# Middle stage PSUM layout: a seven-bank work ring, with the router logits and the position sums sharing the eighth bank

A Trainium2 kernel in raw Bass, reviewed for correctness before it was run.

## The reference

~~~python
import numpy as np
import jax
import jax.numpy as jnp
def _softmax(x, axis=-1):
    return jax.nn.softmax(x, axis=axis)
def _gelu(x):
    return jax.nn.gelu(x, approximate=True)
def _silu(x):
    return jax.nn.silu(x)
def _sigmoid(x):
    return jax.nn.sigmoid(x)
def _layernorm(x, axis=-1, eps=1e-05):
    m = jnp.mean(x, axis=axis, keepdims=True)
    v = jnp.var(x, axis=axis, keepdims=True)
    return (x - m) / jnp.sqrt(v + eps)
def _scatter_add(tgt, idx, src, axis=0):
    return tgt.at[idx].add(src)
def _segment_sum(src, seg, n):
    return jax.ops.segment_sum(src, seg, n)
kernel_name = 'mk_conv_attn_hybrid_d2_conv_nchw512_r4_80571e'
def setup_inputs(seed: int=0):
    np.random.seed(seed)
    _w = jnp.asarray
    def _rec_inputs():
        import jax
        import jax.numpy as jnp
        _gk = jax.random.key(seed)
        x = -0.0002928 + 1 * jax.random.normal(jax.random.fold_in(_gk, 1), (8, 128, 32, 32), jnp.float32)
        return x
    x = _rec_inputs()
    def _L0_conv_setup():
        import jax, jax.numpy as jnp
        import numpy as np
        NUM_HEADS = 8
        HEAD_DIM = 16
        SCALE = HEAD_DIM ** (-0.5)
        key = jax.random.key(seed)
        k_x, k_wp, k_bp, k_wo, k_bo = jax.random.split(key, 5)
        C = 128
        inner = NUM_HEADS * HEAD_DIM
        return {'x': jax.random.normal(k_x, (8, C, 32, 32), dtype=jnp.float32), 'w_proj': jax.random.normal(k_wp, (C, 3 * inner), dtype=jnp.float32) * C ** (-0.5), 'b_proj': jax.random.normal(k_bp, (3 * inner,), dtype=jnp.float32) * 0.02, 'w_out': jax.random.normal(k_wo, (inner, C), dtype=jnp.float32) * inner ** (-0.5), 'b_out': jax.random.normal(k_bo, (C,), dtype=jnp.float32) * 0.02}
    _L0_conv_all = _L0_conv_setup()
    _L0_conv_in = {k: v for k, v in _L0_conv_all.items() if k in ('w_proj', 'b_proj', 'w_out', 'b_out')}
    del _L0_conv_all
    def _L1_attn_setup():
        import jax, jax.numpy as jnp
        import numpy as np
        Q_THRESH = 0.25
        K_THRESH = 0.25
        V_THRESH = 0.3
        MASK_THRESH = 0.1
        NEG_INF = -1000000000.0
        def _spike(u, threshold):
            return (u >= threshold).astype(u.dtype)
        key = jax.random.key(seed)
        k1, k2, k3, k4 = jax.random.split(key, 4)
        B, L, D = (4, 1024, 128)
        x_seq = jax.random.normal(k1, (B, L, D), dtype=jnp.float32)
        Wq = jax.random.normal(k2, (D, D), dtype=jnp.float32) / np.sqrt(D)
        Wk = jax.random.normal(k3, (D, D), dtype=jnp.float32) / np.sqrt(D)
        Wv = jax.random.normal(k4, (D, D), dtype=jnp.float32) / np.sqrt(D)
        return {'x_seq': x_seq, 'Wq': Wq, 'Wk': Wk, 'Wv': Wv}
    _L1_attn_all = _L1_attn_setup()
    _L1_attn_in = {k: v for k, v in _L1_attn_all.items() if k in ('Wq', 'Wk', 'Wv')}
    del _L1_attn_all
    def _L1_ffn_setup():
        import jax, jax.numpy as jnp
        import numpy as np
        E, D, H = (8, 128, 512)
        B, N = (8, 128)
        key = jax.random.key(seed)
        ks = jax.random.split(key, 4)
        def init(k, shape, fan_in):
            return jax.random.normal(k, shape, jnp.float32) * (1.0 / np.sqrt(fan_in))
        return {'x': jax.random.normal(ks[0], (B, N, D), jnp.float32), 'Wr': init(ks[1], (D, E), D), 'br': jnp.zeros((E,), jnp.float32), 'W1': init(ks[2], (E, D, H), D), 'b1': jnp.zeros((E, H), jnp.float32), 'W2': init(ks[3], (E, H, D), H), 'b2': jnp.zeros((E, D), jnp.float32)}
    _L1_ffn_all = _L1_ffn_setup()
    _L1_ffn_in = {k: v for k, v in _L1_ffn_all.items() if k in ('Wr', 'br', 'W1', 'b1', 'W2', 'b2')}
    del _L1_ffn_all
    return {'x': x, 'L0_conv_w_proj': _L0_conv_in['w_proj'], 'L0_conv_b_proj': _L0_conv_in['b_proj'], 'L0_conv_w_out': _L0_conv_in['w_out'], 'L0_conv_b_out': _L0_conv_in['b_out'], 'L1_attn_Wq': _L1_attn_in['Wq'], 'L1_attn_Wk': _L1_attn_in['Wk'], 'L1_attn_Wv': _L1_attn_in['Wv'], 'L1_ffn_Wr': _L1_ffn_in['Wr'], 'L1_ffn_br': _L1_ffn_in['br'], 'L1_ffn_W1': _L1_ffn_in['W1'], 'L1_ffn_b1': _L1_ffn_in['b1'], 'L1_ffn_W2': _L1_ffn_in['W2'], 'L1_ffn_b2': _L1_ffn_in['b2']}
def reference(x, L0_conv_w_proj, L0_conv_b_proj, L0_conv_w_out, L0_conv_b_out, L1_attn_Wq, L1_attn_Wk, L1_attn_Wv, L1_ffn_Wr, L1_ffn_br, L1_ffn_W1, L1_ffn_b1, L1_ffn_W2, L1_ffn_b2):
    import jax
    import jax.numpy as jnp
    def _L0_conv_ref(x, w_proj, b_proj, w_out, b_out):
        import jax, jax.numpy as jnp
        import numpy as np
        NUM_HEADS = 8
        HEAD_DIM = 16
        SCALE = HEAD_DIM ** (-0.5)
        B, C, H, W = x.shape
        N = H * W
        tokens = x.reshape(B, C, N).transpose(0, 2, 1)
        qkv = (tokens @ w_proj + b_proj).reshape(B, N, NUM_HEADS, 3 * HEAD_DIM)
        q, k, v = jnp.split(qkv, 3, axis=-1)
        attn = jnp.einsum('bihd,bjhd->bijh', q, k) * SCALE
        attn = jax.nn.softmax(attn, axis=2)
        res = jnp.einsum('bijh,bjhd->bihd', attn, v).reshape(B, N, NUM_HEADS * HEAD_DIM)
        out = res @ w_out + b_out + tokens
        return out.transpose(0, 2, 1).reshape(B, C, H, W)
    def _L1_attn_ref(x_seq, Wq, Wk, Wv):
        import jax, jax.numpy as jnp
        import numpy as np
        Q_THRESH = 0.25
        K_THRESH = 0.25
        V_THRESH = 0.3
        MASK_THRESH = 0.1
        NEG_INF = -1000000000.0
        def _spike(u, threshold):
            return (u >= threshold).astype(u.dtype)
        B, L, D = x_seq.shape
        u_q = jnp.einsum('bld,ed->ble', x_seq, Wq)
        u_k = jnp.einsum('bld,ed->ble', x_seq, Wk)
        u_v = jnp.einsum('bld,ed->ble', x_seq, Wv)
        s_q = _spike(u_q, Q_THRESH)
        s_k = _spike(u_k, K_THRESH)
        s_v = _spike(u_v, V_THRESH)
        score = jnp.einsum('bld,bmd->blm', s_q, s_k)
        causal = jnp.triu(jnp.ones((L, L), dtype=bool), k=1)
        score = jnp.where(causal, NEG_INF, score)
        router_mask = (score > MASK_THRESH).astype(x_seq.dtype)
        out_spike = jnp.einsum('blm,bmd->bld', router_mask, s_v)
        return out_spike
    def _L1_ffn_ref(x, Wr, br, W1, b1, W2, b2):
        import jax, jax.numpy as jnp
        import numpy as np
        E, D, H = (8, 128, 512)
        B, N = (8, 128)
        b, n, d = x.shape
        xt = x.reshape(-1, d)
        route_prob = jax.nn.softmax(xt.astype(jnp.float32) @ Wr + br, axis=-1)
        routes = jnp.argmax(route_prob, axis=-1)
        p_max = jnp.max(route_prob, axis=-1)
        def expert_step(acc, inp):
            w1, bb1, w2, bb2, e = inp
            h = jax.nn.gelu(xt @ w1 + bb1, approximate=False)
            y = h @ w2 + bb2
            return (acc + y * (routes == e)[:, None].astype(y.dtype), None)
        out, _ = jax.lax.scan(expert_step, jnp.zeros_like(xt), (W1, b1, W2, b2, jnp.arange(E)))
        out = out * (p_max / jax.lax.stop_gradient(p_max))[:, None]
        return out.reshape(b, n, d)
    def _gn(v, G=32, eps=1e-05):
        B_, C_, H_, W_ = v.shape
        g = v.reshape(B_, G, C_ // G, H_, W_)
        m = jnp.mean(g, axis=(2, 3, 4), keepdims=True)
        s = jnp.var(g, axis=(2, 3, 4), keepdims=True)
        return ((g - m) / jnp.sqrt(s + eps)).reshape(v.shape)
    def _ln_c(v, eps=1e-06):
        m = jnp.mean(v, axis=1, keepdims=True)
        s = jnp.var(v, axis=1, keepdims=True)
        return (v - m) / jnp.sqrt(s + eps)
    def _ln_t(v, eps=1e-05):
        m = jnp.mean(v, axis=-1, keepdims=True)
        s = jnp.var(v, axis=-1, keepdims=True)
        return (v - m) / jnp.sqrt(s + eps)
    def _to_tokens(v):
        B_, C_, H_, W_ = v.shape
        return v.reshape(B_, C_, H_ * W_).transpose(0, 2, 1)
    def _from_tokens(t, like):
        B_, C_, H_, W_ = like.shape
        return t.transpose(0, 2, 1).reshape(B_, C_, H_, W_)
    x = _L0_conv_ref(x, L0_conv_w_proj, L0_conv_b_proj, L0_conv_w_out, L0_conv_b_out)
    t = _to_tokens(x)
    t = t + _L1_attn_ref(_ln_t(t), L1_attn_Wq, L1_attn_Wk, L1_attn_Wv)
    t = t + _L1_ffn_ref(_ln_t(t), L1_ffn_Wr, L1_ffn_br, L1_ffn_W1, L1_ffn_b1, L1_ffn_W2, L1_ffn_b2)
    x = _from_tokens(t, x)
    return x
_drawn_inputs = setup_inputs
def setup_inputs(seed=0):
    import zlib
    import numpy as np
    out = dict(_drawn_inputs(seed))
    spreads = {'L1_ffn_br': (0.0, 0.8), 'L1_ffn_b1': (0.0, 2.0), 'L1_ffn_b2': (0.0, 2.0)}
    factors = {'L1_ffn_Wr': 8.0, 'L1_ffn_W1': 8.0, 'L1_ffn_W2': 8.0}
    for name, (base, spread) in spreads.items():
        noise = np.random.default_rng([zlib.crc32(name.encode()), seed]).standard_normal(out[name].shape)
        drawn = base * np.exp(spread * noise) if base else spread * noise
        out[name] = jnp.asarray(drawn.astype(out[name].dtype))
    for name, factor in factors.items():
        out[name] = (out[name] * factor).astype(out[name].dtype)
    return out
~~~

## The kernel before

This version passed the check below.

Parts that the change does not touch are left out, as marked.

~~~python
import concourse.bass as bass
from concourse import mybir
from contextlib import ExitStack
F32 = mybir.dt.float32
BF16 = mybir.dt.bfloat16
I32 = mybir.dt.int32
U32 = mybir.dt.uint32
ALU = mybir.AluOpType
ACT = mybir.ActivationFunctionType
AX = mybir.AxisListType
B, C, N = 8, 128, 1024
HEADS, DH = 8, 16
G = 2
HG = HEADS // G
GROWS = HG * DH
P = 128
KT = N // P
HALF = N // 2
TILES = B * KT
QK_SCALE = DH ** -0.5
Q_THRESH, K_THRESH, V_THRESH, MASK_THRESH = 0.25, 0.25, 0.3, 0.1
LN_EPS = 1e-5
E, HID = 8, 512
HC = HID // P
PARTS = 3
RUN_A = (0, 0, 3)
RUNS_B = [(0, 1, 2), (0, 2, 1)]
A, BB = 0, 64
RUN_ROWS = DH * 3
MROWS = 2
STEPS = UNITS = B * G
QB = HG * KT // 2
STACK_BUFS, TWIN_BUFS = 3, 2
STACK_DMAS, TWIN_DMAS = 9, 6
LEAD_DMAS = 4
BLOCKS = 2 * KT
S_BANKS, M_BANKS = 4, 3
S_KINDS = ("score", "proj", "v", "bias", "back", "mturn", "out")
M_KINDS = ("max", "oturn")
PROBS = 4
COPY_AT = (KT, 0)
AHEAD_FIRST, AHEAD_MAX = 22, 26
OUTS = 4
ROUNDS = ((0, 4), (1, 5), (2, 0), (3, 1), (4, 2), (5, 3))
# ... lines 45 to 65 left out
def job_order():
# ... lines 67 to 70 left out
    for t in range(STEPS * BLOCKS):
        maxima = min(2, 2 * UNITS * QB - m)
        put(10 * t, "block", (t // BLOCKS, t % BLOCKS, m, maxima))
        put(10 * t + 12, "pv", (t // BLOCKS, t % BLOCKS))
# ... lines 75 to 117 left out
ORDER = job_order()
USES = [use for job in ORDER for use in begun_by(job)]
S_USE = {use: n for n, use in enumerate(u for u in USES if u[0] in S_KINDS)}
M_USE = {use: n for n, use in enumerate(u for u in USES if u[0] in M_KINDS)}
# ... lines 122 to 130 left out
FILL = fill_counts()
# ... lines 132 to 144 left out
def attention_kernel(nc, sb, psum, sem, x, w_proj, b_proj, w_out, b_out, t_all, mv, ident, identb, parts_dram,
# ... lines 146 to 154 left out
    b_sum = sb("b_sum", [P, 1], F32)
    full = [[sb(f"full{s}{h}", [P, HALF], F32) for h in range(2)] for s in range(2)]
    rest = sb("rest", [P, HALF], F32)
    parts = [sb(f"parts{s}", [P, PARTS, N], BF16) for s in range(2)]
    stack_q = [sb(f"stack_q{i}", [P, 2, HG, HALF], BF16) for i in range(STACK_BUFS)]
    stack_k = [sb(f"stack_k{i}", [P, HG, N], BF16) for i in range(STACK_BUFS)]
    twin_q = [sb(f"twin_q{i}", [RUN_ROWS, 2, HG, HALF], BF16) for i in range(TWIN_BUFS)]
    twin_k = [sb(f"twin_k{i}", [RUN_ROWS, HG, HALF], BF16) for i in range(TWIN_BUFS)]
    v_sb = [sb(f"v_sb{i}", [P, KT, HEADS, 32], F32) for i in range(2)]
    probs = sb("probs", [P, PROBS, HG, HALF], F32)
    neg_half = [sb(f"neg_half{i}", [P, 2, QB], F32) for i in range(2)]
    neg_max = [sb(f"neg_max{i}", [P, QB], F32) for i in range(2)]
    m_parts = [sb(f"m_parts{i}", [P, MROWS, QB], BF16) for i in range(2)]
    m_rows = [sb(f"m_rows{i}", [MROWS * QB, P], BF16) for i in range(2)]
    o_sb = sb("o_sb", [P, 2, HALF], F32)
    inv = [sb(f"inv{i}", [P, KT // 2, HG], F32) for i in range(2)]
    o_t = sb("o_t", [P, KT, C], F32)
    o_n = sb("o_n", [P, 2, HALF], F32)
    stats = sb("stats_a", [P, KT, 6], F32)
    scratch = sb("scratch", [P, 1], F32)
    ring = [psum(f"ring{i}", [P, HALF], F32) for i in range(S_BANKS)]
    slot = [psum(f"slot{i}", [P, HALF], F32) for i in range(M_BANKS)]
    acc = psum("acc", [P, HALF], F32)
    s_w = sem("s_w")
    s_b = [sem(f"s_b{i}") for i in range(2)]
# ... lines 180 to 210 left out
    N_CONST = 4
    PARTS_DMAS = 2 * G
    PUT_DMAS = (2, 3, 2)
# ... lines 214 to 223 left out
    def block_parts(n):
        s, half = proj_place(n)
        cols = slice(half * HALF, (half + 1) * HALF)
        return full[s][half], [parts[s][:, c if s == 0 else PARTS - 1 - c, cols] for c in range(PARTS)]
    RUNS_AT_A = [(A, *RUN_A)]
    RUNS_AT_B = [(BB, *RUNS_B[0]), (BB + 2 * DH, *RUNS_B[1])]
    RUNS_TWIN = [(0, *RUNS_B[0]), (2 * DH, *RUNS_B[1])]
    def load_q(eng, dst, b, g, runs, halves, done):
        for row, cq, _, n in runs:
            for half in halves:
                eng.dma_start(dst[row:row + n * DH, half, :, :],
                              parts_dram[b % 2, 0, g, cq:cq + n].rearrange("c (d h) n -> (c d) h n", d=DH)
                              [:, :, half * HALF:(half + 1) * HALF]).then_inc(done, 16)
    def load_k(eng, dst, b, g, runs, done, keys=N):
        for row, _, ck, n in runs:
# ... lines 239 to 241 left out
    with nc.Block() as block:
        @block.sync
        def _(sp):
# ... lines 245 to 261 left out
            def load_twin(u):
                i, b, g = u % TWIN_BUFS, u // G, u % G
                if u >= TWIN_BUFS:
                    wait_filled(sp, ("max", (2 * QB * (u - TWIN_BUFS + 1) - 1, 0)))
                load_k(sp, twin_k[i], b, g, RUNS_TWIN, s_twin[i], HALF)
                load_q(sp, twin_q[i], b, g, RUNS_TWIN, (0, 1), s_twin[i])
            def put_max_rows(q):
# ... lines 269 to 287 left out
            put(0, 1, 0, 1, 2, slice(0, N), s_put[0])
            put(0, 0, 0, 0, 2, slice(0, HALF), s_put[0])
            sp.wait_ge(s_put[0], 16 * PUT_DMAS[0])
            load_k(sp, stack_k[0], 0, 0, RUNS_AT_B, s_lead)
            load_k(sp, twin_k[0], 0, 0, RUNS_TWIN, s_lead, HALF)
            sp.wait_ge(s_early, 8)
            put(0, 0, 0, 0, 2, slice(HALF, N), s_put[1])
            sp.wait_ge(s_split, 4)
            put(0, 1, 0, 0, 1, slice(0, N), s_put[1])
# ... lines 297 to 397 left out
        def _(pe):
# ... lines 399 to 415 left out
            def maximum(out, m, half):
# ... lines 417 to 419 left out
                if half:
                    rows = slice(BB, BB + RUN_ROWS)
                    return pe.matmul(out[:, :], stack_q[u % STACK_BUFS][rows, qhalf, h, cols],
                                     stack_k[u % STACK_BUFS][rows, h, HALF:N], start=True, stop=True)
                return pe.matmul(out[:, :], twin_q[u % TWIN_BUFS][:, qhalf, h, cols],
                                 twin_k[u % TWIN_BUFS][:, h, :], start=True, stop=True)
# ... lines 426 to 471 left out
            for job in ORDER:
# ... lines 473 to 492 left out
                elif kind == "proj":
# ... lines 494 to 497 left out
                    if b == 0:
                        pe.wait_ge(s_perm, 1 if s else 2)
                    pe.matmul(out[:, :], w_qk[s][:, :], xp[b % 2][:, half * HALF:(half + 1) * HALF],
                              start=True, stop=True).then_inc(s_fill[0], 1)
                elif kind == "v":
                    b, half = args
                    w_v = w_all[:, :].rearrange("c (h t d) -> c h t d", t=3, d=DH)[:, :, 2, :]
                    for k in range(KT // 2):
                        tok = half * HALF + k * P
                        mm = pe.matmul(out[:, k * P:(k + 1) * P].rearrange("p (h d) -> p h d", d=DH),
                                       xp[b % 2][:, tok:tok + P], w_v, start=True, stop=True)
# ... lines 509 to 524 left out
                elif kind == "out":
# ... lines 526 to 529 left out
                    for q in range(2):
                        tok = (2 * k + q) * P
                        dst = out[:, q * C:(q + 1) * C]
                        pe.matmul(dst, o_n[:, k // 2, tok % HALF:tok % HALF + P], w_o[:, :], start=True, stop=False)
                        mm = pe.matmul(dst, xr[:, tok:tok + P], ident[:, :], start=False, stop=True)
                    mm.then_inc(s_fill[0], 1)
# ... lines 536 to 616 left out
                    wait_filled(act, use)
                    act.activation(o_n[:, half, :], ps[:, :], ACT.Copy).then_inc(emptied, 1)
                elif kind == "out":
                    b, k = args
                    first = b * KT + 2 * k
                    wait_filled(act, use)
                    act.activation(t_all[:, first:first + 2, :].rearrange("p q c -> p (q c)"),
                                   ps[:, 0:2 * C], ACT.Copy).then_inc(emptied, 1)
        @block.vector
        def _(dve):
            def maximum(use):
                m, half = use[1]
                q, k = m // QB, m % QB
                n = M_USE[use]
                if q >= 2 and k == 0:
                    dve.wait_ge(s_mp, q - 1)
                wait_filled(dve, use)
                dve.tensor_reduce(neg_half[q % 2][:, half, k:k + 1], slot[n % M_BANKS][:, :], AX.X, ALU.max,
                                  negate=True).then_inc(m_empty[n % M_BANKS], 1)
            def least(q):
                for use in last_maxima(q):
                    wait_taken(dve, use)
                dve.tensor_tensor(neg_max[q % 2][:, :], neg_half[q % 2][:, 0, :], neg_half[q % 2][:, 1, :],
                                  ALU.min).then_inc(s_least, 1)
            dve.wait_ge(s_b[0], 16 * G)
            dve.tensor_scalar(b_q[:, :], b_qk[0][:, :], QK_SCALE, None, ALU.mult).then_inc(s_bq, 1)
            for n in range(4):
                src, part = block_parts(n)
                wait_taken(dve, ("proj", (0, n)))
                dve.tensor_tensor(probs[:, n, 0, :], src[:, :], part[0], ALU.subtract).then_inc(s_early, 1)
                dve.wait_ge(s_early, 2 * n + 1)
                dve.tensor_copy(part[1], probs[:, n, 0, :]).then_inc(s_early, 1)
            dve.wait_ge(s_early, 8)
            for n in range(4):
                _, part = block_parts(n)
                dve.tensor_tensor(part[2], probs[:, n, 0, :], part[1], ALU.subtract).then_inc(s_split, 1)
            for job in ORDER:
                kind, args = job
                if kind in ("block", "solo"):
                    for use in filled_by(job):
                        if use[0] == "max":
                            maximum(use)
                            q = use[1][0] // QB
                            if use == last_maxima(q)[-1]:
                                least(q)
                elif kind == "oturn":
                    s, half = args
                    b, g = s // G, s % G
                    use, n = job, M_USE[job]
                    heads = slot[n % M_BANKS][:, :].rearrange("p (k h d) -> p k h d", h=HG, d=32)
                    if b and g == 0:
                        wait_filled(dve, ("back", (b - 1, half)))
                    wait_filled(dve, use)
                    dve.reciprocal(inv[half][:, :, :], heads[:, :, :, DH]).then_inc(s_inv, 1)
                    dve.wait_ge(s_inv, 2 * s + half + 1)
                    dve.tensor_tensor(o_t[:, half * (KT // 2):(half + 1) * (KT // 2), g * GROWS:(g + 1) * GROWS]
                                      .rearrange("p k (h d) -> p k h d", d=DH), heads[:, :, :, 0:DH],
                                      inv[half][:, :, :].unsqueeze(3).broadcast_to([P, KT // 2, HG, DH]),
                                      ALU.mult).then_inc(m_empty[n % M_BANKS], 1)
                elif kind == "stats":
                    b, k = args
                    wait_taken(dve, ("out", (b, k)))
                    if b:
                        dve.wait_ge(s_aggr, OUTS * (b - 1) + k + 1)
                    for t in range(2 * k, 2 * k + 2):
                        last = dve.bn_stats(stats[:, t, :], t_all[:, b * KT + t, :])
                    last.then_inc(s_stat, 1)
                elif kind == "aggr":
                    b, k = args
                    dve.wait_ge(s_stat, OUTS * b + k + 1)
                    for t in range(2 * k, 2 * k + 2):
                        last = dve.bn_aggr(mv[:, b * KT + t, :], stats[:, t, :])
                    last.then_inc(s_aggr, 1)
def tile_of(ap, n):
    return ap[:, bass.ds(n, 1), :].rearrange("p a s -> p (a s)")
RING = 6
MASKS = [(m, lo, min(lo + HALF, N)) for m in range(KT) for lo in range((m + 1) * P, N, HALF)]
SCORES = [("mask", i) for i in range(4)] + [("diag", 0)] + [("mask", i) for i in range(4, 7)] + [("diag", 1)]
SCORES += [("mask", i) for i in range(7, len(MASKS))]
ROW = C + 1
REGION = (TILES + 1) * P
SLOTS = TILES + E - 1
FILLERS = E + SLOTS - TILES
def round_jobs(r):
    jobs = []
    spikes = []
    if r + 1 < B:
        spikes = [("spike", r + 1, (s, half)) for s in range(2) for half in range(2)]
        spikes += [("spike_v", r + 1, j) for j in range(2)]
    if 0 <= r < B:
        for i, (kind, n) in enumerate(SCORES):
            jobs.append((kind, r, n))
            if i % 2 and spikes:
                jobs.append(spikes.pop(0))
            if i == 5 and r >= 2:
                jobs.append(("sum", r - 2, None))
        jobs.append(("count", r, 0))
    jobs += spikes
    if r + 2 < B:
        jobs += [("turn", r + 2, j) for j in range(2)]
    if r == B:
        jobs.append(("sum", r - 2, None))
    if r >= 1:
        jobs += [("turn2", r - 1, j) for j in range(2)]
    if 0 <= r < B:
        jobs.append(("count", r, 1))
    if r >= 1:
        jobs.append(("logit", r - 1, None))
    if r == B:
        jobs.append(("sum", r - 1, None))
    return jobs
STAGE = [("turn", 0, j) for j in range(2)]
STAGE += [job for r in range(-1, B + 1) for job in round_jobs(r)]
IN_RING = [job for job in STAGE if job[0] not in ("logit", "sum")]
PLACE = {job: n for n, job in enumerate(IN_RING)}
def taker(job):
    return "dve" if job[0] in ("spike", "spike_v", "diag", "count") else "act"
def taken_counts():
    done, counts = {"act": 0, "dve": 0}, {}
    for job in IN_RING:
        done[taker(job)] += 1
        counts[job] = done[taker(job)]
    return counts
TAKEN = taken_counts()
def paces(r):
    jobs = [job for job in round_jobs(r) if job in PLACE]
    return [jobs[k * len(jobs) // KT] for k in range(KT)]
POOL_Z, DVE_Z2 = 4, 4
def scalar_z(b):
    return (KT - POOL_Z) * (b == 2) + (KT * (b - 1) - POOL_Z) * (b > 2)
def middle_stage(nc, sb, psum, sem, w_raw, s_raw, wr, br, t_all, z_all, mv, var1, rstd1, power, z,
                 ident, rows_in, tails, p_max, gain, slot_expert,
                  slot_start, slot_row, tail_row, s_sent, s_tail, s_table, load_weights):
    w_t = sb("w_t", [P, 3, C], F32)
    w_r = sb("w_r", [P, E], F32)
    b_r = sb("b_r", [1, KT, E], F32)
    one_row = sb("one_row", [1, P], F32)
    shift1 = sb("shift1", [P, TILES], F32)
    stats = sb("stats", [P, KT, 6], F32)
    mv2 = sb("mv2", [P, TILES, 2], F32)
    var2 = sb("var2", [P, TILES], F32)
    rstd2 = sb("rstd2", [P, TILES], F32)
    shift2 = sb("shift2", [P, TILES], F32)
    zt = [sb(f"zt{i}", [P, N], F32) for i in range(2)]
    zt2 = [sb(f"zt2_{i}", [P, N], F32) for i in range(2)]
    spikes = [[sb(f"spikes{i}{s}", [P, N], BF16) for s in range(2)] for i in range(2)]
    spikes_v = [sb(f"spikes_v{i}", [P, KT, C], BF16) for i in range(2)]
    diag = [sb(f"diag{i}", [P, KT, P], BF16) for i in range(2)]
    mask = [sb(f"mask{i}", [P, KT, N], BF16) for i in range(2)]
    causal = sb("causal", [P, P], BF16)
    before = sb("before", [P, P], BF16)
    ones = sb("ones", [P, P], BF16)
    rank = sb("rank", [P, E], F32)
    chosen = [sb(f"chosen{i}", [P, KT + 1, E], BF16) for i in range(2)]
    logit = sb("logit", [P, KT, E], F32)
    prob = sb("prob", [P, KT, E], F32)
    work = sb("work", [P, KT, E], F32)
    place = sb("place", [P, KT, E], F32)
    above = sb("above", [P, KT, E], F32)
    own = sb("own", [P, KT, E], F32)
    col = [sb(f"col{i}", [P, KT], F32) for i in range(5)]
    run = [sb(f"run{i}", [P, E], F32) for i in range(2)]
    pos = sb("pos", [P, TILES], U32)
    region = sb("region", [P, E], F32)
    n_e = sb("n_e", [P, E], I32)
    tiles_i = sb("tiles_i", [P, E], I32)
    tiles_e = sb("tiles_e", [P, E], F32)
    end_e = sb("end_e", [P, E], F32)
    gap_e = sb("gap_e", [P, E], F32)
    ones_e = sb("ones_e", [P, E], F32)
    slot_no = sb("slot_no", [P, SLOTS], F32)
    slot_f = sb("slot_f", [P, SLOTS], F32)
    past = sb("past", [P, SLOTS, E], F32)
    bank = [psum(f"bank{i}", [P, HALF], F32) for i in range(RING)]
    ps_logit = psum("ps_logit", [P, KT * E], F32)
    ps_sum = psum("ps_sum", [P, (KT + 1) * E], F32)
    s_w = sem("m_w")
    s_c = sem("m_c")
    s_cut = sem("m_cut")
    s_wt = sem("m_wt")
    s_wc = sem("m_wc")
    s_var1 = sem("m_var1")
    s_rstd1 = sem("m_rstd1")
    s_shift1 = sem("m_shift1")
    s_za = sem("m_za")
    s_zp = sem("m_zp")
    s_fill = sem("m_fill")
    s_taken = {"act": sem("m_act"), "dve": sem("m_dve")}
    s_stat = sem("m_stat")
    s_aggr = sem("m_aggr")
    s_var2 = sem("m_var2")
    s_rstd2 = sem("m_rstd2")
    s_shift2 = sem("m_shift2")
    s_z2d = sem("m_z2d")
    s_z2a = sem("m_z2a")
    s_logit = sem("m_logit")
    s_less = sem("m_less")
    s_exp = sem("m_exp")
    s_chosen = sem("m_chosen")
    s_sum = sem("m_sum")
    s_pos = sem("m_pos")
    s_v = sem("m_v")
    N_CONST = 11
    LAST = slice((B - 1) * KT, B * KT)
    def wait_filled(eng, job):
        eng.wait_ge(s_fill, PLACE[job] + 1)
    def wait_taken(eng, job):
        eng.wait_ge(s_taken[taker(job)], TAKEN[job])
    def bank_of(job):
        return bank[PLACE[job] % RING]
    def sync(sp):
        sp.dma_start(w_r[:, :], wr).then_inc(s_w, 16)
        sp.dma_start(b_r[:, :, :], br.unsqueeze(0).unsqueeze(0).broadcast_to([1, KT, E])).then_inc(s_w, 16)
        load_weights(sp)
        sp.wait_ge(s_cut, 4)
        sp.dma_start(rows_in[E * REGION:E * REGION + (FILLERS - E) * P, :].rearrange("(i p) c -> p i c", p=P),
                     tails[:, E:FILLERS, :]).then_inc(s_tail, 16)
        for e in range(E):
            sp.wait_ge(s_pos, B + 1)
            row = sp.value_load(tail_row[0:1, e:e + 1], min_val=0, max_val=E * REGION - P)
            sp.dma_start(rows_in[bass.ds(row, P), :], tails[:, e, :]).then_inc(s_tail, 16)
    def gpsimd(pool):
        def fill(ap, value):
            pool.memset(ap, value).then_inc(s_c, 1)
        def count_up(ap, pattern, base, channel):
            pool.iota(ap, pattern, base=base, channel_multiplier=channel,
                      allow_small_or_imprecise_dtypes=True).then_inc(s_c, 1)
        fill(causal[:, :], 1.0)
        fill(before[:, :], 1.0)
        fill(one_row[:, :], 1.0)
        pool.wait_ge(s_c, 3)
        pool.affine_select(out=causal[:, :], in_=causal[:, :], compare_op=ALU.is_ge, fill=0.0, base=0,
                           pattern=[[1, P]], channel_multiplier=-1).then_inc(s_cut, 1)
        pool.affine_select(out=before[:, :], in_=before[:, :], compare_op=ALU.is_gt, fill=0.0, base=0,
                           pattern=[[1, P]], channel_multiplier=-1).then_inc(s_cut, 1)
        def z_of(b):
            wait_filled(pool, ("turn", b - 2, 0))
            for k in range(POOL_Z):
                t = b * KT + k
                pool.tensor_scalar(z[b % 2][:, k, :], t_all[:, t, :], mv[:, t:t + 1, 0], rstd1[:, t:t + 1],
                                   ALU.subtract, ALU.mult).then_inc(s_zp, 1)
        def scatter(b, k):
            t = b * KT + k
            if k == 0:
                pool.wait_ge(s_pos, b + 1)
                pool.wait_ge(s_z2d, (b + 1) * DVE_Z2)
                pool.wait_ge(s_z2a, (b + 1) * (KT - DVE_Z2))
            pool.indirect_dma_start(rows_in, bass.IndirectOffsetOnAxis(ap=pos[:, t:t + 1], axis=0),
                                    z_all[:, t, :], None).then_inc(s_sent, 16)
        def inverse_root(b):
            cols = slice(b * KT, (b + 1) * KT)
# ... lines 868 to 918 left out
    def tensor(pe):
        def weights():
            pe.wait_ge(s_raw, 48)
            for n in range(3):
                mm = pe.transpose(bank[RING - 1][:, n * C:(n + 1) * C], w_raw[:, n, :], ident[:, :])
            mm.then_inc(s_wt, 1)
            pe.wait_ge(s_wc, 1)
        def free_bank(job):
            n = PLACE[job]
            if n >= RING:
                wait_taken(pe, IN_RING[n - RING])
            return bank_of(job)
        def turn(job):
            _, b, j = job
            if b == 2 and j == 0:
                pe.wait_ge(s_zp, POOL_Z)
            elif b >= 2:
                pe.wait_ge(s_za, scalar_z(b) - 4 * (1 - j))
            out = free_bank(job)
            for q in range(4):
                mm = pe.transpose(out[:, q * P:(q + 1) * P], z[b % 2][:, j * 4 + q, :], ident[:, :])
            mm.then_inc(s_fill, 1)
        def turn2(job):
            _, b, j = job
            pe.wait_ge((s_z2d, s_z2a)[j], (b + 1) * 4)
            out = free_bank(job)
            for q in range(4):
                mm = pe.transpose(out[:, q * P:(q + 1) * P], z_all[:, b * KT + j * 4 + q, 0:C], ident[:, :])
            mm.then_inc(s_fill, 1)
        def spike(job):
            _, b, (s, half) = job
            wait_taken(pe, ("turn", b, half))
            out = free_bank(job)
            pe.matmul(out[:, :], w_t[:, s, :], zt[b % 2][:, half * HALF:(half + 1) * HALF],
                      start=True, stop=True).then_inc(s_fill, 1)
        def spike_v(job):
            _, b, j = job
            out = free_bank(job)
            for q in range(4):
                tok = j * 4 + q
                mm = pe.matmul(out[:, q * C:(q + 1) * C], zt[b % 2][:, tok * P:(tok + 1) * P], w_t[:, 2, :],
                               start=True, stop=True)
            mm.then_inc(s_fill, 1)
        def score(job):
            _, b, i = job
            m, lo, hi = MASKS[i]
            out = free_bank(job)
            pe.matmul(out[:, 0:hi - lo], spikes[b % 2][1][:, m * P:(m + 1) * P], spikes[b % 2][0][:, lo:hi],
                      start=True, stop=True).then_inc(s_fill, 1)
        def on_diagonal(job):
            _, b, j = job
            if j == 0:
                for s in range(2):
                    for half in range(2):
                        wait_taken(pe, ("spike", b, (s, half)))
            out = free_bank(job)
            for q in range(4):
                cols = slice((j * 4 + q) * P, (j * 4 + q + 1) * P)
                mm = pe.matmul(out[:, q * P:(q + 1) * P], spikes[b % 2][1][:, cols], spikes[b % 2][0][:, cols],
                               start=True, stop=True)
            mm.then_inc(s_fill, 1)
        def count(job):
            _, b, j = job
            wait_taken(pe, ("diag", b, j))
            wait_taken(pe, ("mask", b, (4, len(MASKS) - 1)[j]))
            wait_taken(pe, ("spike_v", b, j))
            out = free_bank(job)
            for q in range(4):
                l = j * 4 + q
                for m in range(l + 1):
                    keys = diag[b % 2][:, l, :] if m == l else mask[b % 2][:, m, l * P:(l + 1) * P]
                    mm = pe.matmul(out[:, q * C:(q + 1) * C], keys, spikes_v[b % 2][:, m, :],
                                   start=(m == 0), stop=(m == l))
            mm.then_inc(s_fill, 1)
        def logits(b):
            if b:
                pe.wait_ge(s_less, b)
            out = ps_logit
            pe.matmul(out[:, :], one_row[:, :], b_r[:, :, :].rearrange("o k e -> o (k e)"), start=True, stop=False)
            for j in range(2):
                wait_taken(pe, ("turn2", b, j))
            for k in range(KT):
                mm = pe.matmul(out[:, k * E:(k + 1) * E], zt2[b % 2][:, k * P:(k + 1) * P], w_r[:, :],
                               start=False, stop=(k == KT - 1))
            mm.then_inc(s_logit, 1)
        def sums(b):
            pe.wait_ge(s_chosen, b + 1)
            if b:
                pe.wait_ge(s_pos, b)
            flat = chosen[b % 2][:, :, :].rearrange("p t e -> p (t e)")
            out = ps_sum
            pe.matmul(out[:, :], before[:, :], flat, start=True, stop=False)
            for d in range(1, KT + 1):
                mm = pe.matmul(out[:, d * E:(KT + 1) * E], ones[:, :], flat[:, 0:(KT + 1 - d) * E],
                               start=False, stop=(d == KT))
            mm.then_inc(s_sum, 1)
        do = {"turn": turn, "turn2": turn2, "spike": spike, "spike_v": spike_v, "mask": score, "diag": on_diagonal, "count": count}
        for job in STAGE:
            kind, b, _ = job
            if kind == "logit":
                if b == 0:
                    pe.wait_ge(s_w, 32)
                    pe.wait_ge(s_c, 3)
                logits(b)
            elif kind == "sum":
                if b == 0:
                    pe.wait_ge(s_c, N_CONST)
                    pe.wait_ge(s_cut, 2)
                sums(b)
            else:
                do[kind](job)
                if job == ("turn", 0, 1):
                    weights()
    def scalar(act):
        def turned(job, to, last):
            _, b, j = job
            wait_filled(act, job)
            if b >= 2:
                last(b - 2)
            act.activation(to[b % 2][:, j * HALF:(j + 1) * HALF], bank_of(job)[:, :],
                           ACT.Copy).then_inc(s_taken["act"], 1)
        def masked(job):
            _, b, i = job
            m, lo, hi = MASKS[i]
            if b >= 2 and i == 0:
                for j in range(2):
                    wait_filled(act, ("count", b - 2, j))
            wait_filled(act, job)
            act.activation(mask[b % 2][:, m, lo:hi], bank_of(job)[:, 0:hi - lo],
                           ACT.Sign).then_inc(s_taken["act"], 1)
        def z_of(b, k):
            t = b * KT + k
            act.activation(z[b % 2][:, k, :], t_all[:, t, :], ACT.Identity, bias=shift1[:, t:t + 1],
                           scale=rstd1[:, t:t + 1]).then_inc(s_za, 1)
        def z2_of(b):
            act.wait_ge(s_shift2, b + 1)
            for t in range(b * KT + DVE_Z2, (b + 1) * KT):
                act.activation(z_all[:, t, 0:C], t_all[:, t, :], ACT.Identity, bias=shift2[:, t:t + 1],
                               scale=rstd2[:, t:t + 1]).then_inc(s_z2a, 1)
        def exp(b):
            act.wait_ge(s_less, b + 1)
            act.activation(prob[:, :, :], logit[:, :, :], ACT.Exp).then_inc(s_exp, 1)
        def weights():
            act.wait_ge(s_wt, 1)
            act.activation(w_t[:, :, :], bank[RING - 1][:, 0:3 * C].rearrange("p (n c) -> p n c", n=3),
                           ACT.Copy).then_inc(s_wc, 1)
        for job in STAGE:
            kind, b, args = job
            if kind == "mask":
                masked(job)
                if b + 3 < B and args < KT:
                    if args == 0:
                        wait_filled(act, ("turn", b + 1, 1))
                        if b + 3 == B - 1:
                            act.wait_ge(s_shift1, 2)
                    z_of(b + 3, args)
                if b and args == len(MASKS) - 1:
                    z2_of(b - 1)
            elif kind == "turn":
                turned(job, zt, lambda back: wait_filled(act, ("spike_v", back, 1)))
                if job == ("turn", 0, 1):
                    weights()
# ... lines 1081 to 1089 left out
    def vector(dve):
# ... lines 1091 to 1102 left out
        def spiked(job):
# ... lines 1104 to 1107 left out
            wait_filled(dve, job)
            taken(dve.tensor_scalar(spikes[b % 2][s][:, half * HALF:(half + 1) * HALF], bank_of(job)[:, :],
                                    (Q_THRESH, K_THRESH)[s], None, ALU.is_ge))
        def spiked_v(job):
# ... lines 1112 to 1157 left out
        def less_max(b):
            dve.wait_ge(s_logit, b + 1)
            seen = ps_logit[:, :].rearrange("p (t e) -> p t e", e=E)
            step(dve.tensor_reduce(col[0][:, :], seen, AX.X, ALU.max))
            dve.tensor_tensor(logit[:, :, :], seen, over_e(col[0][:, :]), ALU.subtract).then_inc(s_less, 1)
        def choose(b, beside=lambda k: None):
            dve.wait_ge(s_exp, b + 1)
# ... lines 1165 to 1184 left out
        def positions(b):
            dve.wait_ge(s_sum, b + 1)
            so_far = region if b == 0 else run[b % 2]
            seen = ps_sum[:, :].rearrange("p (t e) -> p t e", e=E)
            step(dve.tensor_tensor(above[:, :, :], seen[:, 0:KT, :], over_t(so_far[:, :]), ALU.add))
            step(dve.tensor_tensor(own[:, :, :], above[:, :, :], chosen[b % 2][:, 0:KT, :], ALU.mult))
            step(dve.tensor_tensor(run[(b + 1) % 2][:, :], seen[:, KT, :], so_far[:, :], ALU.add))
            step(dve.tensor_reduce(col[4][:, :], own[:, :, :], AX.X, ALU.add))
            dve.tensor_copy(pos[:, b * KT:(b + 1) * KT], col[4][:, :]).then_inc(s_pos, 1)
        def table():
            total = run[B % 2]
            dve.tensor_copy(tail_row[:, :], total[:, :]).then_inc(s_pos, 1)
            step(dve.tensor_tensor(n_e[:, :], total[:, :], region[:, :], ALU.subtract))
            step(dve.tensor_scalar(tiles_i[:, :], n_e[:, :], P - 1, None, ALU.add))
# ... lines 1199 to 1204 left out
            step(dve.tensor_reduce(slot_f[:, :], past[:, :, :], AX.X, ALU.add))
            dve.tensor_scalar(slot_expert[:, :], slot_f[:, :], float(E - 1), None, ALU.min)
            dve.tensor_scalar(slot_start[:, :], slot_f[:, :], float(E - 1), float(HID), ALU.min,
                              ALU.mult).then_inc(s_table, 1)
            step(dve.tensor_tensor(past[:, :, :], past[:, :, :], gap_e[:, :].unsqueeze(1).broadcast_to([P, SLOTS, E]),
# ... lines 1210 to 1254 left out
def expert_stage(nc, sb, sem, bank, zt2, all_taken, weights, s_ew, s_sent, s_tail, s_table, s_told, ident, slot_expert, slot_start,
# ... lines 1256 to 1258 left out
    X_RING, Y_RING = 8, 4
# ... lines 1260 to 1274 left out
    GROUP = 24
    def groups():
        return [(s, min(GROUP, SLOTS - s)) for s in range(0, SLOTS, GROUP)]
    def wait_told(eng, s):
        eng.wait_ge(s_told[s % Y_RING], 16 * (s // Y_RING + 1))
# ... lines 1280 to 1385 left out
def result_stage(nc, sb, sem, bank, zt, all_up, z_all, t_all, gain, ident, rows_tok, s_told, out):
    RINGS, Y_RING = 4, 4
    ps = bank[0:RINGS]
    LOADS = [(0, KT // 2), (KT // 2, KT // 2)] + [(b * KT, KT) for b in range(1, B)]
# ... lines 1390 to 1394 left out
    def turned(n):
        return zt[n % RINGS // 2][:, n % 2 * HALF:(n % 2 + 1) * HALF]
    def load(eng, n):
        t, count = LOADS[n]
# ... lines 1399 to 1429 left out
    def sync(sp):
# ... lines 1431 to 1433 left out
        for n in range(2 * B):
            sp.wait_ge(s_oc, n + 1)
            sp.dma_start(out[n // 2, :, n % 2 * HALF:(n % 2 + 1) * HALF],
                         turned(n)).then_inc(s_out[n % RINGS], 16)
        for r in range(RINGS):
            sp.wait_ge(s_out[r], 16 * len(range(r, 2 * B, RINGS)))
    return sync, tensor, scalar, vector
def build(nc, x, w_proj, b_proj, w_out, b_out, wq, wk, wv, wr, br, w1, b1, w2, b2, out):
    rows_in = nc.dram_tensor("rows_in", [E * REGION + (FILLERS - E) * P, ROW], F32).ap()
    rows_tok = nc.dram_tensor("rows_tok", [B * N + FILLERS * P, C], F32).ap()
    parts_dram = nc.dram_tensor("parts_dram", [2, 2, G, 3, GROWS, N], BF16).ap()
    def allocators(ctx):
        return (lambda n, s, d: ctx.enter_context(nc.sbuf_tensor(n, s, d)),
                lambda n, s, d: ctx.enter_context(nc.psum_tensor(n, s, d)),
                lambda n: ctx.enter_context(nc.semaphore(n)))
    with ExitStack() as top:
# ... lines 1450 to 1501 left out
        with ExitStack() as ctx:
            sb, psum, sem = allocators(ctx)
            middle, bank, zt, zt2, all_taken = middle_stage(nc, sb, psum, sem, w_raw, s_raw, wr, br, t_all, z_all, mv_a,
                                                   var1, rstd1, power, z, ident,
                                                   rows_in, tails, p_max, gain, slot_expert, slot_start, slot_row, tail_row,
# ... lines 1507 to 1535 left out
_INS = ['x', 'L0_conv_w_proj', 'L0_conv_b_proj', 'L0_conv_w_out', 'L0_conv_b_out', 'L1_attn_Wq', 'L1_attn_Wk',
        'L1_attn_Wv', 'L1_ffn_Wr', 'L1_ffn_br', 'L1_ffn_W1', 'L1_ffn_b1', 'L1_ffn_W2', 'L1_ffn_b2']
def kernel(**inputs):
# ... lines 1539 to 1543 left out
    for name in _INS:
# ... lines 1545 to 1548 left out
        args.append(nc.dram_tensor(f"in_{name}", a.shape, mybir.dt.from_np(a.dtype), kind="ExternalInput").ap())
    args.append(nc.dram_tensor("out_0", (B, C, N), F32, kind="ExternalOutput").ap())
# ... lines 1551 to 1554 left out
~~~

## The change

The middle stage gives its matmul ring one more PSUM bank, so TensorE can run further ahead of the engines that empty it. To free that bank, the small router-logit and running-count outputs, 64 and 72 fp32 columns, become two column ranges of one bank, `ps_small`. Extra semaphore waits in `logits` and `sums` keep TensorE from writing one range while VectorE reads the other.

~~~diff
--- before.py
+++ after.py
@@ -688,9 +688,9 @@
                         last = dve.bn_aggr(mv[:, b * KT + t, :], stats[:, t, :])
                     last.then_inc(s_aggr, 1)
 def tile_of(ap, n):
     return ap[:, bass.ds(n, 1), :].rearrange("p a s -> p (a s)")
-RING = 6
+RING = 7
 MASKS = [(m, lo, min(lo + HALF, N)) for m in range(KT) for lo in range((m + 1) * P, N, HALF)]
 SCORES = [("mask", i) for i in range(4)] + [("diag", 0)] + [("mask", i) for i in range(4, 7)] + [("diag", 1)]
 SCORES += [("mask", i) for i in range(7, len(MASKS))]
 ROW = C + 1
@@ -787,10 +787,11 @@
     slot_no = sb("slot_no", [P, SLOTS], F32)
     slot_f = sb("slot_f", [P, SLOTS], F32)
     past = sb("past", [P, SLOTS, E], F32)
     bank = [psum(f"bank{i}", [P, HALF], F32) for i in range(RING)]
-    ps_logit = psum("ps_logit", [P, KT * E], F32)
-    ps_sum = psum("ps_sum", [P, (KT + 1) * E], F32)
+    ps_small = psum("ps_small", [P, HALF], F32)
+    ps_logit = ps_small[:, 0:KT * E]
+    ps_sum = ps_small[:, KT * E:(2 * KT + 1) * E]
     s_w = sem("m_w")
     s_c = sem("m_c")
     s_cut = sem("m_cut")
     s_wt = sem("m_wt")
@@ -992,8 +993,10 @@
             mm.then_inc(s_fill, 1)
         def logits(b):
             if b:
                 pe.wait_ge(s_less, b)
+            if b >= 2:
+                pe.wait_ge(s_pos, b - 1)
             out = ps_logit
             pe.matmul(out[:, :], one_row[:, :], b_r[:, :, :].rearrange("o k e -> o (k e)"), start=True, stop=False)
             for j in range(2):
                 wait_taken(pe, ("turn2", b, j))
@@ -1001,8 +1004,9 @@
                 mm = pe.matmul(out[:, k * E:(k + 1) * E], zt2[b % 2][:, k * P:(k + 1) * P], w_r[:, :],
                                start=False, stop=(k == KT - 1))
             mm.then_inc(s_logit, 1)
         def sums(b):
+            pe.wait_ge(s_less, min(b + 2, B))
             pe.wait_ge(s_chosen, b + 1)
             if b:
                 pe.wait_ge(s_pos, b)
             flat = chosen[b % 2][:, :, :].rearrange("p t e -> p (t e)")
~~~

## The check

The check is the build for the chip, then a run in the instruction-level simulator with its race detector on. The run must end, and the outputs must be finite and agree with the reference within bounds. The ways it can end:

A. it passes
B. a data race: two accesses to the same memory (SBUF, PSUM or DRAM) that nothing orders, a PSUM bank conflict among them
C. a semaphore race: a wait that different increments can meet, or an increment or clear that is not ordered with a wait and can change what the wait sees
D. deadlock or hang: instructions wait on each other for ever, whether the build finds the cycle, the simulator stops, or the run times out
E. NaN or inf turns up in an output or on the way
F. wrong values: finite, but they differ from the reference by more than the check allows
G. a read of memory that was never written or still holds another tile's data, or an access out of bounds
H. the build refuses the kernel: no space, an operand or instruction that the hardware rules do not allow, or a check of the builder such as low-precision accumulation
I. the chip stops the program with an error

## The review, before the run

**Space and shapes: safe.** PSUM now holds seven `bank` tensors plus `ps_small`, eight banks in all. `ps_logit` is columns 0:64 and `ps_sum` is 64:136, disjoint and inside 512. Both are access patterns, and the later `[:, :]` slices and rearranges still fit.

**Accumulation bits: safe.** `start=True` clears the written-bits of the whole bank on the 32-partition quadrants the matmul writes (the Trainium skill, "PSUM — Partial Sum Buffer"). Each logits or sums group is issued whole before the other begins. Bits are cleared, not data, so a finished result survives.

**Weight transposes: safe.** `bank[RING - 1]` is now `bank[6]`. PE waits on `s_wc` before ring place 6 reuses it.

**Ring reuse of banks: safe.** `free_bank` waits for the taker of place n − 7, so each bank is emptied before it is refilled.

**What the ring wait ordered besides the banks: not safe.** `score` has no wait of its own for `spikes`. Only `on_diagonal` waits for the spike jobs, and `SCORES` puts four masks before the first diagonal. The first masks therefore rely on `free_bank`.

The first ring places are:
- 0, 1: turn(0, 0) and turn(0, 1)
- 2, 3: spike s=0, halves 0 and 1
- 4, 5: spike s=1, halves 0 and 1
- 6, 7: spike_v
- 8, 9: turn(1, 0) and turn(1, 1)
- 10: mask 0 of batch 0

Mask 0 has m=0, lo=128, hi=640. It reads `spikes[0][1][:, 0:128]`, which VectorE writes in place 4, and both halves of `spikes[0][0]`.

With RING 6, place 10 waits for place 4 (DVE taken ≥ 3), which is exactly enough. With RING 7 it waits for place 3 (DVE taken ≥ 2).

No earlier PE wait closes the gap:
- Place 5 waits only for ACT's turn.
- Place 6 waits for nothing.
- Places 7 and 8 wait for the ACT turns in places 0 and 1.
- Place 9 waits for place 2 (DVE taken ≥ 1).

ACT does not relay the third DVE increment in those jobs either. So the DVE write of the first key spikes and the PE read of them have no order. Timing probably hides it, since several fp32 matmuls lie between, but a happens-before detector should report it in round 0.

Later rounds are covered. There the last key spike lies at least 11 places before the next mask 0, and intervening ring waits reach it.

**New waits against PE order: a deadlock behind the race.** Round 2 appends `("sum", 0)` at `i == 5` and `("logit", 1)` at its end. PE order is therefore L0, S0, L1, S1, and so on.

`sums(0)` now runs `pe.wait_ge(s_less, min(b + 2, B))`, that is `s_less >= 2`. The second increment comes from `less_max(1)`, which waits for `s_logit >= 2`. That needs `logits(1)`, which is behind `sums(0)` on the same in-order queue. PE would stop in round 2 for ever. The wait assumes L(b+1) comes before S(b).

**Bank sharing, if that wait were corrected.** `logits(b)` follows `sums(b-1)`, but its new wait `s_pos >= b - 1` covers only `positions(b-2)`. The reads of `positions(b-1)` would need `s_pos >= b` or another ordering wait. Execution does not get that far.

**Numerics and initialisation:** the arithmetic is unchanged. The unordered spike read is the only new chance of reading unwritten bytes.

**Least trust:** mask 0 of batch 0, then the `s_less` wait in `sums`. The version cannot pass. The question is which fault is reported first. The unordered read is in round 0 and the stuck wait in round 2, so a detector that stops at the access reports the race. A detector that credits a wait with every increment already made, or that reports only after the run, would leave the hang first.

Chances: A 1%, B 55%, C 1%, D 39%, E 1%, F 1%, G 1%, H 1%, I 0%.

Forecast: B

## The result

The version failed with a data race.

~~~text
RaceCondition: Single-core race (core 0)
READ(spikes01) without proper synchronization with prior op WRITE(spikes01) which is DVE instruction #1267, but this READ is only synchronized with DVE instructions through #1266.
Prior Instruction I-22043 : DVE TensorScalarPtr wait:S[m_fill]>=5 out=[dt.bfloat16@spikes01_set:[[1024, 128], [1, 512]]] in=[dt.float32@bank4_set:[[512, 128], [1, 512]], 0.25] op0=AluOpType.is_ge reverse0=False op1=AluOpType.bypass reverse1=False apply_transpose=False is_tensor_scalar_addr=False is_scalar_tensor_tensor=False is_tensor_tensor_scan=False negate_second_output=False  update:S[m_dve]++1
Current Instruction I-17036 :  PE Matmult wait:S[m_dve]>=2 out=[dt.float32@bank3_set:[[512, 128], [1, 512]]] in=[dt.bfloat16@spikes00_set+128:[[1024, 128], [1, 512]], dt.bfloat16@spikes01_set:[[1024, 128], [1, 128]]] start_tensor_calc=True stop_tensor_calc=True tile_size=(128, 128) tile_position=(0, 0)  update:S[m_fill]++1
~~~

## The repair

A later version passed the same check. Against the failing version:

~~~diff
--- before.py
+++ after.py
@@ -957,18 +957,22 @@
             out = free_bank(job)
             for q in range(4):
                 tok = j * 4 + q
                 mm = pe.matmul(out[:, q * C:(q + 1) * C], zt[b % 2][:, tok * P:(tok + 1) * P], w_t[:, 2, :],
                                start=True, stop=True)
             mm.then_inc(s_fill, 1)
         def score(job):
             _, b, i = job
             m, lo, hi = MASKS[i]
+            if i == 0:
+                for s in range(2):
+                    for half in range(2):
+                        wait_taken(pe, ("spike", b, (s, half)))
             out = free_bank(job)
             pe.matmul(out[:, 0:hi - lo], spikes[b % 2][1][:, m * P:(m + 1) * P], spikes[b % 2][0][:, lo:hi],
                       start=True, stop=True).then_inc(s_fill, 1)
         def on_diagonal(job):
             _, b, j = job
             if j == 0:
                 for s in range(2):
                     for half in range(2):
                         wait_taken(pe, ("spike", b, (s, half)))
@@ -988,30 +992,28 @@
                 l = j * 4 + q
                 for m in range(l + 1):
                     keys = diag[b % 2][:, l, :] if m == l else mask[b % 2][:, m, l * P:(l + 1) * P]
                     mm = pe.matmul(out[:, q * C:(q + 1) * C], keys, spikes_v[b % 2][:, m, :],
                                    start=(m == 0), stop=(m == l))
             mm.then_inc(s_fill, 1)
         def logits(b):
             if b:
                 pe.wait_ge(s_less, b)
-            if b >= 2:
-                pe.wait_ge(s_pos, b - 1)
+                pe.wait_ge(s_pos, b)
             out = ps_logit
             pe.matmul(out[:, :], one_row[:, :], b_r[:, :, :].rearrange("o k e -> o (k e)"), start=True, stop=False)
             for j in range(2):
                 wait_taken(pe, ("turn2", b, j))
             for k in range(KT):
                 mm = pe.matmul(out[:, k * E:(k + 1) * E], zt2[b % 2][:, k * P:(k + 1) * P], w_r[:, :],
                                start=False, stop=(k == KT - 1))
             mm.then_inc(s_logit, 1)
         def sums(b):
-            pe.wait_ge(s_less, min(b + 2, B))
             pe.wait_ge(s_chosen, b + 1)
             if b:
                 pe.wait_ge(s_pos, b)
             flat = chosen[b % 2][:, :, :].rearrange("p t e -> p (t e)")
             out = ps_sum
             pe.matmul(out[:, :], before[:, :], flat, start=True, stop=False)
             for d in range(1, KT + 1):
                 mm = pe.matmul(out[:, d * E:(KT + 1) * E], ones[:, :], flat[:, 0:(KT + 1 - d) * E],
                                start=False, stop=(d == KT))
~~~

## Which parts matter

Each of these was run through the same check:

- only the part of the repair at lines 966 to 966 (from `out = free_bank(job)`) of the failing version: deadlocked ("DeadlockException: Deadlock detected! / simulate(): machine quiescent with 23 timeline(s) still parked — deadlock: /   core 0 I-15535: parked on SemWait { wait: SyncWait { sync_type: semaphore, id: 184, ant_name: Some("m_pos"), wait_mode: sem_ge_imm, wait_value: Some(9), wait_reg: None }, receive_overhead_ns: 0 }")
- only the part of the repair at lines 997 to 998 (from `if b >= 2:`) of the failing version: failed with a data race, as before
- only the part of the repair at lines 1008 to 1008 (from `pe.wait_ge(s_less, min(b + 2, B))`) of the failing version: failed with a data race, as before
- the repair without its part at lines 966 to 966 (from `out = free_bank(job)`) of the failing version: failed with a data race, as before
- the repair without its part at lines 997 to 998 (from `if b >= 2:`) of the failing version: passed the check
- the repair without its part at lines 1008 to 1008 (from `pe.wait_ge(s_less, min(b + 2, B))`) of the failing version: deadlocked ("DeadlockException: Deadlock detected! / simulate(): machine quiescent with 23 timeline(s) still parked — deadlock: /   core 0 I-15535: parked on SemWait { wait: SyncWait { sync_type: semaphore, id: 184, ant_name: Some("m_pos"), wait_mode: sem_ge_imm, wait_value: Some(9), wait_reg: None }, receive_overhead_ns: 0 }")

## Why

The ring wait in `free_bank` did a second job that nothing states. `score` has no wait of its own for `spikes`. In `SCORES`, four masks come before the first diagonal job, and `on_diagonal` is where PE waits for the spike jobs. The first masks therefore relied on `wait_taken(pe, IN_RING[n - RING])`.

Counting `IN_RING` from the start:
- places 0, 1: the two turns of batch 0
- places 2, 3: spike s=0, both halves
- places 4, 5: spike s=1, both halves
- places 6, 7: spike_v
- places 8, 9: the turns of batch 1
- place 10: mask 0 of batch 0

The spike jobs in places 2 to 5 are the first four that VectorE takes, so they raise `m_dve` to 1, 2, 3 and 4.

Mask 0 reads `spikes[0][1][:, 0:128]`, written in place 4, and `spikes[0][0][:, 128:640]`, written in places 2 and 3. With `RING = 6`, place 10 waits for place 4, so `m_dve >= 3` happens to cover every byte. With `RING = 7` it waits for place 3, so `m_dve >= 2`, one short.

The message agrees with this count. The reader is a PE matmul with `wait:S[m_dve]>=2` writing `bank3`, and 10 mod 7 is 3. It reads `spikes00_set+128` and 128 columns of `spikes01`. The writer waits `S[m_fill]>=5` and reads `bank4`, which is place 4.

**The repair of the race.** The waits added to `score` at `i == 0` make PE wait for all four spike jobs, which is `m_dve >= 4` for batch 0. This orders the write before the read, so it is a cure and not a silencing. The runs agree: every version tried without it fails with the same race.

**A second fault stood behind the race.** With only the `score` part applied, the run deadlocks. In PE's order, `sums(0)` comes in round 2 after `i == 5`, and `logits(1)` at the end of that round. `sums(0)` waits for `s_less >= 2`. The second increment comes from `less_max(1)`, which waits for `s_logit >= 2`, and `logits(1)` makes that increment. PE, standing at the earlier `sums(0)`, so waits for its own later `logits(1)`.

The reported park on `m_pos` at 9 is downstream. `sp.wait_ge(s_pos, B + 1)` is one printed wait of that value, and `s_pos` never gets there. Deleting the `s_less` line removes this deadlock: the repair without that deletion deadlocks in the same way. Deleting it alone leaves the race, which occurs earlier, in round 0.

**The change to `s_pos` in `logits` was not needed for the check.** The repair with the old `b - 1` wait passes. For rounds 2 to 7 a likely reason is that `count(r, 1)` waits for diagonal job 1, which stands after `("sum", r - 2)` in `STAGE`, before PE reaches `logits(r - 1)`. This holds if VectorE follows `STAGE`, and its loop is left out.

For round 8, which has no diagonal jobs, the printed lines do not show the order. Nor is it settled whether the checker would report disjoint columns of one bank.

## On a chip

The code leaves PE free to read `spikes[0][1]` before VectorE has written it, and the Trainium skill's architecture overview says engines run in parallel and meet only through semaphores, so stale bytes could give a wrong mask with no error. Whether the timing would ever expose it is not shown, since several matmuls lie between. The `s_less` wait behind it would stop PE on a chip too, by the order in the code.

## The review in hindsight

The forecast was right, and the review named the exact pair of accesses. The deciding step was to ask what the ring wait ordered besides banks and to number the places: "With RING 6, place 10 waits for place 4 (DVE taken ≥ 3), which is exactly enough. With RING 7 it waits for place 3 (DVE taken ≥ 2)." The tool printed that same wait value and the same two spike tensors.

The review also found the stuck `s_less` wait and placed it in round 2, behind the race. The run with only the `score` part of the repair deadlocked, as that predicts; the round itself rests on the code order and not on the message.

One point was left open. On the shared bank it said the reads of `positions(b-1)` "would need `s_pos >= b` or another ordering wait" and stopped there. The repair with the old wait passed. For most rounds the printed `wait_taken(pe, ("diag", b, j))` in `count` was a candidate for that other wait, subject to VectorE's loop, which is left out.

## What to carry to other kernels

When a ring of buffers gets deeper, each reuse wait reaches one job less far for every buffer added. List every read that has no wait of its own, count which earlier write the old depth covered, and give each such read an explicit wait. When a wait is added to an in-order queue, check that the work producing its value neither stands later in that same queue nor depends on work that does. One fault can hide another: here, removing the race alone uncovered a deadlock.
